# A change to a kernel

A Trainium2 kernel in raw Bass. Each change is traced through the code before it is run; then its result is given, and at the end why.

## The inputs

From the reference program:

~~~python
kernel_name = 'mk_early_fusion_embed_d1_tok_img768_r4_80bb74'
~~~

The reference program's inputs, by name, type and shape:

~~~text
x: float32 [32, 3, 96, 96]
x_txt: int32 [32, 32]
L0_tok_W: float32 [192, 3840]
L0_tok_b: float32 [192]
L0_tok_gamma: float32 [192]
L0_tok_beta: float32 [192]
L0_txt_weight: float32 [50257, 192]
L0_attn_qkv_w: float32 [576, 192]
L0_attn_qkv_b: float32 [576]
L0_attn_proj_w: float32 [192, 192]
L0_attn_proj_b: float32 [192]
L0_ffn_f_know: float32 [128, 192, 128]
L0_ffn_r_know: float32 [128, 128, 192]
L0_ffn_W_fk: float32 [192, 64]
L0_ffn_b_fk: float32 [64]
L0_ffn_W_rk: float32 [192, 64]
L0_ffn_b_rk: float32 [64]
L0_ffn_emb_fk: float32 [128, 64]
L0_ffn_emb_rk: float32 [128, 64]
~~~

## The kernel

This version passes the check below. Parts that the changes do not touch are left out, as marked.

~~~python
from contextlib import ExitStack
import numpy as np
import concourse.bass as bass
from concourse import mybir
F32 = mybir.dt.float32
BF16 = mybir.dt.bfloat16
I32 = mybir.dt.int32
U32 = mybir.dt.uint32
U16 = mybir.dt.uint16
ALU = mybir.AluOpType
ACT = mybir.ActivationFunctionType
AX = mybir.AxisListType
BATCH, CHANNELS, IMAGE, PATCH = 32, 3, 96, 16
D = 192
HALF = D // 2
HALO = 2 * (IMAGE // PATCH) + 2
GRID = IMAGE // PATCH
NPATCH = GRID * GRID
NTEXT = 32
S = NPATCH + NTEXT
T = BATCH * S
QUADS = BATCH // 4
BLOCK_F = 8 * 8 * CHANNELS
# ... lines 24 to 28 left out
TILES = 2 * FULL + 1
# ... lines 30 to 35 left out
P = 128
NT = T // P
HALVED = P // 2
PARTS = ((0, 9), (9, NT))
SPILLS = tuple((end - first) * P * K4 // HALVED for first, end in PARTS for r in range(2))
SPILL_AT = tuple(sum(SPILLS[:q]) for q in range(4))
PART_ROWS = tuple((NE + SPILLS[2 * g]) * HALVED for g in range(2))
PT = HEADS * (HD + 1)
FIRST, LAST = 4, 24
# ... lines 45 to 47 left out
GROUP = 4
PART_GROUPS = tuple(n // (GROUP * P) for n in PART_ROWS)
PART_MAIN = NE * HALVED // (GROUP * P)
# ... lines 51 to 57 left out
CHUNK = 8
# ... lines 59 to 65 stand in the diff
        def sb(name, shape, dt=F32):
            return ctx.enter_context(nc.sbuf_tensor(name, shape, dt))
        sem = {}
        def S_(name):
            sem[name] = ctx.enter_context(nc.semaphore(name))
        def dram(name, shape, dt=F32):
            return nc.dram_tensor(name, shape, dt, kind="Internal").ap()
        h0 = dram("h0", [T, D])
# ... lines 74 to 78 left out
        ident = sb("ident", [P, P])
# ... lines 80 to 85 left out
        eps_col = sb("eps_col", [P, 1])
        minus_half = sb("minus_half", [P, 1])
# ... lines 88 to 94 left out
        wa = early[:, 0:16 * D].rearrange("p (s d) -> p s d", d=D)
        wl = early[:, 16 * D:24 * D].rearrange("p (s d) -> p s d", d=D)
        wma = early[:, 24 * D:28 * D].rearrange("p (s d) -> p s d", d=D)
        wml = early[:, 28 * D:30 * D].rearrange("p (s d) -> p s d", d=D)
# ... lines 99 to 105 left out
        w_rt = sb("w_rt", [HALF, 2, P])
# ... lines 107 to 114 stand in the diff
        wp = sb("wp", [HALF, 2, D])
# ... lines 116 to 128 stand in the diff
        stat = sb("stat", [S, 8])
# ... lines 130 to 138 left out
        work = sb("work", [P, 2, TILES, S])
# ... lines 140 to 148 left out
        emb_s = sb("emb_s", [P, 2, DS])
# ... lines 150 to 155 stand in the diff
        t_xT = sb("t_xT", [HALF, 2, P])
# ... lines 157 to 191 left out
        m_flat.append(t_h[:, 2:4].rearrange("p a d -> p (a d)"))
        m_xT = [m[:, 0:2 * P].rearrange("p (c s) -> p c s", c=2) for m in m_flat]
        m_y = sb("m_y", [P, DEPTH, GROUP, D])
        m_yh = m_y[:].rearrange("p g t f -> p (g t f)")[:, 0:DEPTH * GROUP * R].rearrange("p (g t f) -> p g t f", g=DEPTH, t=GROUP)
# ... lines 196 to 208 stand in the diff
            "pt_mm", "pt_copied", "o_mm", "o_done", "ot_mm", "ot_copied", "proj_mm", "h1_done", "h1_out0", "h1_out1",
# ... lines 210 to 224 left out
            return b * 8 + (16 - 8 * par)
# ... lines 226 to 235 stand in the diff
            return not is_static(b) or lo <= b <= hi
# ... lines 237 to 250 left out
        def matrix_numbers(eng, q, jj):
            at = SPILL_AT[q] + (jj - PART_MAIN) * 2 * GROUP
# ... lines 253 to 259 left out
        class Steps:
            def __init__(self, eng, name, per_tile):
                self.eng, self.sem, self.per, self.at, self.base = eng, sem[name], per_tile, per_tile, 0
# ... lines 263 to 265 left out
            def done(self, ins):
                ins.then_inc(self.sem, 1)
                self.at += 1
            def wait(self):
                self.eng.wait_ge(self.sem, self.base + self.at)
        def logits_of(i):
            return bank[(2, 5, 6)[i % 3]][:, 0:2 * NE].rearrange("p (r n) -> p r n", r=2)
        h0_pairs = h0.rearrange("(q s) d -> q s d", s=S)
# ... lines 274 to 295 stand in the diff
            def load_residual(b, par):
# ... lines 297 to 304 stand in the diff
            sp.dma_start(wp[:], w_proj).then_inc(sem["biases_in"], 16)
            sp.dma_start(w_rt[:], w_route).then_inc(sem["biases_in"], 16)
            sp.dma_start(rt_b[:], route_bias).then_inc(sem["biases_in"], 16)
            sp.dma_start(emb_n[:], emb).then_inc(sem["biases_in"], 16)
# ... lines 309 to 323 stand in the diff
                sp.wait_ge(sem["h1_done"], b + 1)
                sp.dma_start(h1[bass.ds(b * S, S), :], h1b[:, par, :]).then_inc(sem[f"h1_out{par}"], 16)
            slots_x_flat = [rows.rearrange("(p s) d -> p (s d)", p=P) for rows in slots_x]
            slots_g_flat = [rows.rearrange("(p s) d -> p (s d)", p=P) for rows in slots_g]
# ... lines 328 to 334 left out
            def slot(b, m):
# ... lines 336 to 341 stand in the diff
                    for rows, width in zip(slots_x_flat + slots_g_flat, ZERO_X + ZERO_G):
# ... lines 343 to 356 stand in the diff
                    sp.wait_ge(sem["text_out"], 16 * 32)
                if is_static(b) and b == BATCH - 1:
# ... lines 359 to 369 left out
            sp.wait_ge(sem["slots_zeroed"], 4 * 16 * N_ZERO)
# ... lines 371 to 375 left out
            def load_rows(g, n):
# ... lines 377 to 380 left out
                at = first_order(g)[n] * GROUP * P
                sp.dma_start(m_x[:, d], slots_x[g][at:at + GROUP * P, :].rearrange("(p t) d -> p t d", p=P)).then_inc(sem[f"m_in{d}"], 16)
# ... lines 383 to 414 left out
            def load_sums(g, n):
# ... lines 416 to 419 left out
                rows = slots_g[g][n * GROUP * P:(n + 1) * GROUP * P, :]
# ... lines 421 to 442 left out
        def _(pool):
# ... lines 444 to 474 left out
            nc.gpsimd.iota(iota_t[:], pattern=[[1, max(SPILLS)]], base=0, channel_multiplier=0,
                           allow_small_or_imprecise_dtypes=True).then_inc(sem["consts"], 1)
            pool.wait_ge(sem["ids_in"], 16)
            for g in range(8):
                nc.gpsimd.indirect_dma_start(text[:, g, :], None, vocab,
                                             bass.IndirectOffsetOnAxis(ids[:, g:g + 1], 0)).then_inc(sem["text_in"], 16)
            def residual(b, par):
# ... lines 482 to 484 left out
                nc.gpsimd.tensor_tensor(hbp[:, par, :], hbr[:, par, :], row_b[0:S, 1, :], ALU.add).then_inc(sem["hbp_done"], 1)
            def spread(b, par):
# ... lines 487 to 489 left out
                for g in range(2):
                    last = nc.gpsimd.tensor_tensor(
                        qbd[:, g, 0:HH * S].rearrange("p (h s) -> p h s", h=HH), qk[:, par, g, :].unsqueeze(1).to_broadcast([HALF, HH, S]),
# ... lines 493 to 511 stand in the diff
                nc.gpsimd.tensor_tensor(mv[:, 4:5], mv[:, 0:1], minus_one[0:n, :], ALU.mult)
                nc.gpsimd.tensor_tensor(mv[:, 2:3], mv[:, 1:2], eps_col[0:n, :], ALU.add).then_inc(sem["ln_eps"], 1)
                pool.wait_ge(sem["ln_eps"], b + 1)
# ... lines 515 to 529 stand in the diff
                if runs(b, 1, BATCH):
                    pool.wait_ge(sem["gap_done"], b)
# ... lines 532 to 539 stand in the diff
                        pool.wait_ge(sem["exp_done"], b - 1)
                    nc.gpsimd.tensor_tensor(sc2[:], sc1[:, 1 - par], smax[:].unsqueeze(2).to_broadcast([P, TILES, S]),
                                            ALU.subtract).then_inc(sem["shifted"], 1)
                if runs(b, 0, BATCH - 3):
# ... lines 544 to 552 stand in the diff
                pool.wait_ge(sem["t_aggr"], i + 1)
                if i >= 2:
                    pool.wait_ge(sem["t_norm"], i - 1)
                nc.gpsimd.tensor_tensor(mv2[:, 1:2], mv2[:, 1:2], eps_col[:], ALU.add).then_inc(sem["t_eps"], 1)
                pool.wait_ge(sem["t_eps"], i + 1)
                nc.gpsimd.tensor_tensor(mv2[:, 2:3], mv2[:, 1:2], minus_half[:], ALU.pow).then_inc(sem["t_rstd"], 1)
                pool.wait_ge(sem["t_rstd"], i + 1)
                nc.gpsimd.tensor_scalar(mv2[:, 3:4], mv2[:, 0:1], mv2[:, 2:3], -1.0, ALU.mult, ALU.mult).then_inc(sem["t_shift"], 1)
# ... lines 561 to 570 left out
            def t_step(i):
# ... lines 572 to 575 left out
                if i == SEARCH:
                    pool.wait_ge(sem["slots_zeroed"], 4 * 16 * N_ZERO)
# ... lines 578 to 582 left out
            def fetch(r, i, src, width):
                if i >= DEPTH:
                    pool.wait_ge(sem[f"summed{r}"], i - DEPTH + 1)
                for k in range(K4):
                    nc.gpsimd.indirect_dma_start(g_in[:, i % DEPTH, k, 0:width], None, src,
                                                 bass.IndirectOffsetOnAxis(s_all[:, r - 1, i, k:k + 1], 0)).then_inc(sem[f"got{i % DEPTH}"], 16)
# ... lines 589 to 609 left out
        def _(act):
            def copy_xt(b, par):
                act.wait_ge(sem["xt_mm"], b + 1)
                if runs(b, 2, BATCH):
# ... lines 614 to 631 stand in the diff
                    last = nc.scalar.activation(qk[:, par, o, :], ps_front[0:HALF, (2 + o) * S:(3 + o) * S],
                                                ACT.Identity, bias=qk_b[:, o:o + 1])
                last.then_inc(sem["qk_copied"], 1)
            def copy_scores(b, par):
# ... lines 636 to 639 left out
                last = nc.scalar.activation(tru[:, par], ps_true[:, 0:TILES * S].rearrange("p (c s) -> p c s", s=S), ACT.Copy)
                last.then_inc(sem["score_copied"], 1)
            def scale(b, par):
# ... lines 643 to 645 left out
# ... lines 646 to 658 stand in the diff
# ... lines 659 to 661 left out
                nc.scalar.activation(pT[:, g, :], ps_pt[g][0:S, 0:SIDE], ACT.Copy).then_inc(sem["pt_copied"], 1)
            def slot(b, m):
# ... lines 664 to 670 left out
                if runs(b, 1, BATCH):
                    act.wait_ge(sem["topk"], b * 16)
                    nc.scalar.activation(work[:, 1 - par], work[:, 1 - par], ACT.Identity, bias=gap_col[:], scale=-GAP).then_inc(sem["gap_done"], 1)
# ... lines 674 to 677 left out
# ... lines 678 to 685 stand in the diff
                        act.wait_ge(sem["proj_mm"], b - 2)
                    nc.scalar.activation(oT[:], ps_front[0:HALF, 0:2 * S].rearrange("p (c s) -> p c s", c=2),
                                         ACT.Copy).then_inc(sem["ot_copied"], 1)
                if runs(b, 0, BATCH - 3):
# ... lines 690 to 697 stand in the diff
                act.wait_ge(sem["t_shift"], i + 1)
                nc.scalar.activation(xn_all[:, i, :], t_h[:, i % DEPTH, :], ACT.Identity, bias=t_mv[:, i % 2, 3:4],
                                     scale=t_mv[:, i % 2, 2:3]).then_inc(sem["t_norm"], 1)
            def t_turned(i):
# ... lines 702 to 704 left out
                nc.scalar.activation(t_xT[:], bank[0][0:HALF, 0:2 * P].rearrange("p (c s) -> p c s", c=2), ACT.Copy).then_inc(sem["t_xt"], 1)
            def t_query(i):
# ... lines 707 to 709 left out
                nc.scalar.activation(t_q[:], bank[7][:, 0:P], ACT.Identity, bias=rt_b[:, 0:1]).then_inc(sem["t_qd"], 1)
# ... lines 711 to 718 left out
            def t_placed(i):
                act.wait_ge(sem["t_pos"], i + 1)
                nc.scalar.activation(place[:, :, i], bank[3 + part_of(i)][:, 0:2 * NE].rearrange("p (r n) -> p r n", r=2), ACT.Copy).then_inc(sem["t_placed"], 1)
# ... lines 722 to 735 left out
            def keep_first(g, n):
# ... lines 737 to 740 left out
                for t in range(GROUP):
                    act.wait_ge(sem["m_mm0"], j * GROUP + t + 1)
                    for h in range(2):
                        rows = slice(h * HALVED, (h + 1) * HALVED)
# ... lines 745 to 747 left out
                at = first_order(g)[n] * GROUP * P
                act.dma_start(slots_h[g][at:at + GROUP * P, :].rearrange("(p t) d -> p t d", p=P), m_yh[:, d]).then_inc(sem[f"m_out{d}"], 16)
# ... lines 750 to 754 left out
            def keep_second(g, j):
# ... lines 756 to 758 left out
                for t in range(GROUP):
                    act.wait_ge(sem["m_mm1"], j * GROUP + t + 1)
                    for h in range(2):
                        rows = slice(h * HALVED, (h + 1) * HALVED)
# ... lines 763 to 767 left out
            for g in range(2):
                for j in range(FIRST_GROUP[g], FIRST_GROUP[g] + PART_GROUPS[g]):
# ... lines 770 to 800 stand in the diff
# ... lines 801 to 803 left out
                for c in range(2):
                    last = nc.tensor.transpose(ps_front[0:HALF, c * S:(c + 1) * S], xn[:, c * HALF:(c + 1) * HALF],
                                               ident[0:S, 0:S])
# ... lines 807 to 837 left out
            def turn_probs(b, par, g):
# ... lines 839 to 844 left out
                at = slice(32 * g, 32 * g + 32)
# ... lines 846 to 856 left out
            def turn_out(b):
                pe.wait_ge(sem["o_done"], b + 1)
                pe.wait_ge(sem["qk_copied"], b + 4 if runs(b, 0, BATCH - 4) else BATCH)
                for c in range(2):
                    last = nc.tensor.transpose(ps_front[0:HALF, c * S:(c + 1) * S], o[:, c * HALF:(c + 1) * HALF],
                                               ident[0:S, 0:S])
# ... lines 863 to 870 stand in the diff
                for g in range(2):
                    last = nc.tensor.matmul(ps_vp[0:S, D:2 * D], oT[:, g, :], wp[:, g, :], start=(g == 0), stop=(g == 1))
                last.then_inc(sem["proj_mm"], 1)
            pe.wait_ge(sem["consts"], 1)
# ... lines 875 to 895 stand in the diff
            def slot(b, m):
# ... lines 897 to 907 left out
                if attended:
# ... lines 909 to 919 stand in the diff
# ... lines 920 to 946 left out
            def t_position(i):
                first = PARTS[part_of(i)][0]
                at = bank[3 + part_of(i)][:, 0:2 * NE]
# ... lines 950 to 965 left out
            def sum_counts(g):
# ... lines 967 to 969 left out
                nc.tensor.matmul(bank[1][:, 2 * NE:2 * NE + 2], upper_in[:], ntile[:], start=True, stop=True).then_inc(sem["base_products"], 1)
# ... lines 971 to 1023 left out
            for g in range(2):
                for t in range(AHEAD):
                    turn_first(FIRST_GROUP[g], t)
                for n, jj in enumerate(first_order(g)):
                    if g == 0 and jj == LATE:
                        pe.wait_ge(sem["f_in1"], 16 * (CHUNKS - LATE))
                    if jj < PART_MAIN:
                        at = [(jj * GROUP + t) * 2 for t in range(GROUP)]
# ... lines 1032 to 1036 left out
            def turn_second(j, t):
# ... lines 1038 to 1042 left out
                nc.tensor.transpose(turn_bank[t][:, 0:P], m_h[:, d, t, :], ident[:]).then_inc(sem["m_turn1"], 1)
# ... lines 1044 to 1063 left out
            for g in range(2):
                for t in range(AHEAD):
                    turn_second(FIRST_GROUP[g], t)
                for jj in range(PART_GROUPS[g]):
                    if jj < PART_MAIN:
                        at = [(jj * GROUP + t) * 2 for t in range(GROUP)]
                        pairs = [[r_all[:, e:e + 2, :].rearrange("p e d -> p (e d)")] for e in at]
                    else:
                        e = matrix_numbers(mybir.EngineType.PE, 2 * g + 1, jj)
                        pairs = [[r_all[:, bass.ds(e[2 * t + h], 1), :].squeeze(1) for h in range(2)] for t in range(GROUP)]
                    second_product(g, FIRST_GROUP[g] + jj, pairs)
        @block.vector
        def _(dve):
# ... lines 1077 to 1082 stand in the diff
                plain()
                nc.vector.bn_aggr(tmv[:, 0:2], tstat[:, 0:6]).then_inc(sem["emb_aggr"], 1)
            def embed_scale(p):
                dve.wait_ge(sem["emb_rstd"], p + 1)
                nc.vector.tensor_scalar(tok[:], tok[:], tmv[:, 0:1], tmv[:, 3:4], ALU.subtract, ALU.mult).then_inc(sem["emb_norm"], 1)
# ... lines 1088 to 1103 left out
            def add_bias_v(b, par):
# ... lines 1105 to 1108 left out
                nc.vector.tensor_tensor(v[:, par, :, 0:HD], ps_vp[0:S, 0:D].rearrange("p (h c) -> p h c", h=HEADS),
                                        row_b[0:S, 0, :].rearrange("p (h c) -> p h c", h=HEADS), ALU.add).then_inc(sem["v_done"], 1)
            def take8(b, par, r):
                base = 16 * b + 4 * r
                halves = (range(0, FULL + 1), range(FULL + 1, TILES))
                for half in range(2):
                    if r > 0 or runs(b, 1, BATCH):
                        dve.wait_ge(sem["topk"], base - 1 + half)
# ... lines 1117 to 1120 left out
                for half in range(2):
                    dve.wait_ge(sem["topk"], base + 1 + half)
# ... lines 1123 to 1126 left out
            def finish(b, par):
# ... lines 1128 to 1131 left out
                nc.vector.tensor_tensor(h1b[:, par, :], ps_vp[0:S, D:2 * D], hbp[:, par, :], ALU.add).then_inc(sem["h1_done"], 1)
            nc.vector.memset(zero[:], 0.0).then_inc(sem["zeroed"], 1)
            nc.vector.memset(v[:], 1.0).then_inc(sem["zeroed"], 1)
            nc.vector.memset(ps_pred[HALVED:P, 2 * FULL * S:TILES * S], 0.0).then_inc(sem["zeroed"], 1)
# ... lines 1136 to 1148 stand in the diff
            dve.wait_ge(sem["emb_steps"], 1)
            nc.vector.tensor_reduce(emb_m[:, 0:2], emb_s[:], AX.X, ALU.add).then_inc(sem["emb_ss"], 1)
            dve.wait_ge(sem["emb_root"], 1)
            nc.vector.tensor_scalar(emb_m[:, 4:6], emb_m[:, 2:4], 1e-8, None, ALU.add).then_inc(sem["emb_steps"], 1)
# ... lines 1153 to 1155 left out
            for r in range(2):
                last = nc.vector.tensor_scalar(emb_s[:, r, :], emb_n[:, r, :], emb_m[:, 6 + r:7 + r], None, ALU.mult)
            last.then_inc(sem["emb_scaled"], 1)
            dve.wait_ge(sem["emb_flip"], 1)
# ... lines 1160 to 1171 stand in the diff
                take = runs(b, 0, BATCH - 1)
# ... lines 1173 to 1179 stand in the diff
                    add_bias_v(b - 1, 1 - par)
                if take:
# ... lines 1182 to 1192 stand in the diff
                    nc.vector.reciprocal(srec[:], attended_v[:, :, HD]).then_inc(sem["srec_done"], 1)
                if front:
                    quantise(b + 1, 1 - par)
                if attended:
# ... lines 1197 to 1199 left out
                    nc.vector.tensor_tensor(o[:].rearrange("p (h c) -> p h c", h=HEADS), attended_v[:, :, 0:HD],
                                            srec[:].unsqueeze(2).to_broadcast([S, HEADS, HD]), ALU.mult).then_inc(sem["o_done"], 1)
                if runs(b, 0, BATCH - 3):
                    norm(b + 2, par)
# ... lines 1204 to 1214 stand in the diff
            part_steps = [Steps(dve, f"base_steps{g}", 8) for g in range(2)]
            def take_counts(g):
# ... lines 1217 to 1219 left out
                st.done(nc.vector.tensor_copy(count[:, g], bank[3 + g][:, 0:2 * NE].rearrange("p (q n) -> p q n", q=2)))
# ... lines 1221 to 1356 left out
            def sum_back(r, i, width):
# ... lines 1358 to 1377 left out
                if r == 2:
                    st.wait()
                    dve.wait_ge(sem[f"res_in{i % 2}"], 16 * (i // 2 + 1))
                    nc.vector.tensor_tensor(g_sum[:, d, :], g_sum[:, d, :], t_h[:, i % 2, :], ALU.add).then_inc(sem["summed2"], 1)
# ... lines 1382 to 1405 left out
            beside(turned_second, 0, range(*PARTS[1]), first_sum)
# ... lines 1407 to 1413 stand in the diff
            L0_ffn_b_fk, L0_ffn_W_rk, L0_ffn_b_rk, L0_ffn_emb_fk, L0_ffn_emb_rk):
    n8 = IMAGE // 8
# ... lines 1416 to 1424 stand in the diff
        shifted[ra:ra + 2, ca:ca + 2] = w[s + 1]
    w_shift_a = shifted[:, :, :P].reshape(16, P, D).transpose(1, 0, 2)
    w_shift_l = shifted[:, :, P:].reshape(8, P, D).transpose(1, 0, 2)
    w_mid_a = w[0][:, :, :P].reshape(4, P, D).transpose(1, 0, 2)
    w_mid_l = np.concatenate([w[0][:, 1, P:], w[0][:, 0, P:]], axis=1).transpose(1, 0, 2)
    rows = lambda *v: np.broadcast_to(np.stack(v)[None], (P, len(v), D))
    split = lambda m: m.reshape(2, HALF, -1).transpose(1, 0, 2)
# ... lines 1432 to 1438 stand in the diff
        "w_route": split(np.concatenate([L0_ffn_W_fk, L0_ffn_W_rk], axis=1)),
        "route_bias": np.concatenate([L0_ffn_b_fk, L0_ffn_b_rk])[:, None],
        "emb": np.stack([L0_ffn_emb_fk, L0_ffn_emb_rk], axis=1),
    }
def kernel(**inputs):
# ... lines 1444 to 1449 left out
    for name in _INS:
        a = np.ascontiguousarray(laid[name])
        arrays[f"in_{name}"] = a
        args.append(nc.dram_tensor(f"in_{name}", a.shape, _mybir.dt.from_np(a.dtype), kind="ExternalInput").ap())
    args.append(nc.dram_tensor("out", (BATCH, S, D), F32, kind="ExternalOutput").ap())
# ... lines 1455 to 1457 left out
~~~

## The check

Each version is built for the chip and then run in the instruction-level simulator with its race detector on. The run must end, and the outputs must be finite and agree with the reference within bounds. A version can fail by a data race, a semaphore race, a deadlock, NaN or inf, wrong values, a read of memory that it has not written, or a refusal by the build. The simulator fills memory that was never written with NaN and refuses most reads of bytes that still belong to an earlier tile.

## Change 1, to the kernel above

~~~diff
--- before.py
+++ after.py
@@ -59,7 +59,23 @@
 CHUNKS = NE // CHUNK
 LATE = 13
 EARLY = 7
-def build(nc, a_x, l_x, text_ids, w_shift_a, w_shift_l, w_mid_a, w_mid_l, tok_vec, tok_bias, vocab,
+PATCH_TILES = BATCH * NPATCH // P
+CHUNKS_K = 24
+CHUNK_ORDER = (0, 1, 2, 3, 4, 7, 8, 11, 12, 13, 14, 15, 5, 6, 9, 10, *range(16, CHUNKS_K))
+PLAIN_CHUNKS = 12
+SUMMED_CHUNKS = 16
+EMBED_AT = {}
+for _n in range((PATCH_TILES - 2) * CHUNKS_K):
+    EMBED_AT.setdefault(_n // 8 if _n < 48 else 6 + (_n - 48) // 7, []).append((2 + _n // CHUNKS_K, _n % CHUNKS_K))
+NORM_AT = {max(b for b, work in EMBED_AT.items() if (t, CHUNKS_K - 1) in work) + 1: t for t in range(2, PATCH_TILES)}
+NORM_AT[0] = 1
+LAST_EMBED = max(EMBED_AT)
+def pieces(t):
+    for b in range(t * P // NPATCH, ((t + 1) * P - 1) // NPATCH + 1):
+        lo, hi = max(t * P, b * NPATCH), min((t + 1) * P, (b + 1) * NPATCH)
+        yield b, lo - b * NPATCH, lo - t * P, hi - lo
+STORED = tuple(sum(len(list(pieces(u))) for u in range(t + 1)) for t in range(PATCH_TILES))
+def build(nc, a_x, l_x, text_ids, w_shift_a, w_shift_l, w_mid_a, w_mid_l, tok_vec, vocab,
           w_qkv, qk_bias, row_vec, w_proj, f_know, r_know, w_route, route_bias, emb, out):
     ctx = ExitStack()
     with ctx:
@@ -107,8 +123,7 @@
         rt_b = sb("rt_b", [P, 1])
         emb_t = sb("emb_t", [P, 2 * NE])
         shared_from = (nc.sbuf_base + 31) // 32 * 32
-        tok_row = sb("tok_row", [P, 2, D])
-        tok_b = sb("tok_b", [HALF, 2])
+        tok_row = sb("tok_row", [P, 3, D])
         qkv = sb("qkv", [HALF, 2, 3 * D])
         qk_b = sb("qk_b", [HALF, 4])
         row_b = sb("row_b", [P, 2, D])
@@ -116,13 +131,10 @@
         emb_n = sb("emb_n", [P, 2, DS])
         zero = sb("zero", [P, max(ZERO_X)])
         ids = sb("ids", [P, 8], I32)
-        xa = sb("xa", [P, 4, HALO, HALO])
-        xl = sb("xl", [P, 4, HALO, HALO // 2])
-        tokT = sb("tokT", [HALF, 2, 4 * NPATCH])
-        tok = sb("tok", [2 * NPATCH, D])
-        tok2 = sb("tok2", [2 * NPATCH, D])
-        tstat = sb("tstat", [2 * NPATCH, 8])
-        tmv = sb("tmv", [2 * NPATCH, 4])
+        tok = sb("tok", [P, D])
+        tok2 = sb("tok2", [P, D])
+        tstat = sb("tstat", [P, 8])
+        tmv = sb("tmv", [P, 4])
         hb = sb("hb", [S, 2, D])
         hbr = sb("hbr", [S, 2, D])
         hbp = sb("hbp", [S, 2, D])
@@ -150,6 +162,7 @@
         emb_m = sb("emb_m", [P, 8])
         late_from = shared_from + LATE * CHUNK * 2 * R * 4
         assert nc.sbuf_base <= shared_from + EARLY * CHUNK * 2 * R * 4
+        xp = sb("xp", [P, 2, CHUNKS_K, P])
         sb("pad", [P, (late_from - nc.sbuf_base) // 4])
         t_stat = sb("t_stat", [P, 2, 8])
         t_mv = sb("t_mv", [P, 2, 4])
@@ -196,13 +209,14 @@
         bank = [ctx.enter_context(nc.psum_tensor(f"bank{i}", [P, 512], F32)) for i in range(8)]
         turn_bank = [bank[0], bank[1], bank[6], bank[7]]
         ps_pred, ps_true, ps_spare = bank[0], bank[2], bank[3]
-        ps_front, ps_vp, ps_eo = bank[4], bank[5], bank[7]
+        ps_front, ps_vp = bank[4], bank[5]
+        ps_eo = [bank[7][:, 0:D], bank[3][:, 0:D]]
         ps_pt = (bank[1], bank[6])
         ps_o = ps_pt[1]
         for name in (
-            "consts", "weights_in", "biases_in", "zeroed", "slots_zeroed", "ids_in", "text_in", "text_out",
+            "consts", "wa_in", "wm_in", "wl_in", "tok_in", "biases_in", "zeroed", "slots_zeroed", "ids_in", "text_in", "text_out",
             "c_memset", "c_select", "w_sum",
-            "x_in", "emb_mm", "emb_turned", "emb_copied", "emb_bias", "emb_stat", "emb_aggr", "emb_rstd", "emb_eps", "ln_eps", "ln_eps2", "emb_norm", "emb_gamma", "emb_done", "emb_out",
+            "xa_in0", "xa_in1", "xl_in0", "xl_in1", "emb_mm", "emb_copied", "emb_stat", "emb_aggr", "emb_rstd", "emb_eps", "ln_eps", "ln_eps2", "emb_norm", "emb_gamma", "emb_done", "emb_out",
             "hb_in0", "hb_in1", "hbr_in0", "hbr_in1", "ln_stat", "ln_aggr", "ln_rstd", "ln_done", "hbp_done", "xt_mm", "xt_copied", "qk_mm", "v_mm",
             "qk_copied", "qbd_done", "eqbd_done", "v_done", "score_mm", "score_copied",
             "topk", "dve_steps", "gap_done", "masked", "smax_done", "shifted", "exp_done", "srec_done",
@@ -226,10 +240,6 @@
         def slots_of(eng, slot):
             for b in range(BATCH + 1):
                 slot(b, b % 4)
-        def pair(b, m, ahead):
-            return (b - m % 2) // 2 + ahead
-        def quad(b, m, ahead):
-            return (b - m) // 4 + ahead
         def is_static(b):
             return isinstance(b, int)
         def runs(b, lo, hi):
@@ -274,22 +284,26 @@
         @block.sync
         def _(sp):
             sp.dma_start(ids[:], text_ids).then_inc(sem["ids_in"], 16)
-            def load_images(p):
-                sp.wait_ge(sem["emb_mm"], p)
-                sp.dma_start(xa[:], a_x[p] if is_static(p) else a_x[bass.ds(p, 1)].squeeze(0)).then_inc(sem["x_in"], 16)
-                sp.dma_start(xl[:], l_x[p] if is_static(p) else l_x[bass.ds(p, 1)].squeeze(0)).then_inc(sem["x_in"], 16)
-            load_images(0)
-            sp.dma_start(wa[:], w_shift_a).then_inc(sem["weights_in"], 16)
-            sp.dma_start(wl[:], w_shift_l).then_inc(sem["weights_in"], 16)
-            sp.dma_start(wma[:], w_mid_a).then_inc(sem["weights_in"], 16)
-            sp.dma_start(wml[:], w_mid_l).then_inc(sem["weights_in"], 16)
-            def store_patches(p):
-                sp.wait_ge(sem["emb_done"], p + 1)
-                for j in range(2):
-                    row = (2 * p + j) * S
-                    sp.dma_start(h0[bass.ds(row, NPATCH), :], tok2[j * NPATCH:(j + 1) * NPATCH, :]).then_inc(sem["emb_out"], 16)
+            def load_patches(t, part):
+                if t >= 2:
+                    sp.wait_ge(sem["emb_mm"], t - 1)
+                if part == 0:
+                    sp.dma_start(xp[:, t % 2, 0:16], a_x[t]).then_inc(sem[f"xa_in{t % 2}"], 16)
+                else:
+                    sp.dma_start(xp[:, t % 2, 16:CHUNKS_K], l_x[t]).then_inc(sem[f"xl_in{t % 2}"], 16)
+            load_patches(0, 0)
+            sp.dma_start(wa[:], w_shift_a).then_inc(sem["wa_in"], 16)
+            sp.dma_start(wma[:], w_mid_a).then_inc(sem["wm_in"], 16)
+            sp.dma_start(wml[:], w_mid_l).then_inc(sem["wm_in"], 16)
+            sp.dma_start(wl[:], w_shift_l).then_inc(sem["wl_in"], 16)
+            load_patches(0, 1)
+            sp.dma_start(tok_row[:], tok_vec).then_inc(sem["tok_in"], 16)
+            def store_patches(t):
+                sp.wait_ge(sem["emb_done"], t + 1)
+                for b, row, at, n in pieces(t):
+                    sp.dma_start(h0[b * S + row:b * S + row + n, :], tok2[at:at + n, :]).then_inc(sem["emb_out"], 16)
             def load_h0(b, par):
-                sp.wait_ge(sem["emb_out"], 32 * (b // 2 + 1) if is_static(b) else (b - par) * 16 + 32)
+                sp.wait_ge(sem["emb_out"], 16 * STORED[((b + 1) * NPATCH - 1) // P])
                 if runs(b, 2, BATCH):
                     sp.wait_ge(sem["ln_done"], b - 1)
                 sp.dma_start(hb[:, par, :], h0[bass.ds(b * S, S), :]).then_inc(sem[f"hb_in{par}"], 16)
@@ -297,8 +311,6 @@
                 if runs(b, 2, BATCH):
                     sp.wait_ge(sem["hbp_done"], b - 1)
                 sp.dma_start(hbr[:, par, :], h0[bass.ds(b * S, S), :]).then_inc(sem[f"hbr_in{par}"], 16)
-            sp.dma_start(tok_row[:], tok_vec).then_inc(sem["biases_in"], 16)
-            sp.dma_start(tok_b[:], tok_bias).then_inc(sem["biases_in"], 16)
             sp.dma_start(qkv[:], w_qkv).then_inc(sem["biases_in"], 16)
             sp.dma_start(qk_b[:], qk_bias).then_inc(sem["biases_in"], 16)
             sp.dma_start(row_b[:], row_vec).then_inc(sem["biases_in"], 16)
@@ -309,15 +321,17 @@
             def store_text(g):
                 for j in range(4):
                     sp.dma_start(h0_pairs[4 * g + j, NPATCH:S, :], text[32 * j:32 * j + 32, g, :]).then_inc(sem["text_out"], 16)
+            load_patches(1, 0)
+            load_patches(1, 1)
             sp.wait_ge(sem["text_in"], 16 * 8)
             for g in range(4):
                 store_text(g)
-            load_images(1)
             store_patches(0)
             sp.wait_ge(sem["text_out"], 16 * 16)
             load_h0(0, 0)
             load_h0(1, 1)
-            store_patches(1)
+            load_patches(2, 0)
+            load_patches(2, 1)
             load_h0(2, 0)
             sp.wait_ge(sem["zeroed"], 5)
             def store_h1(b, par):
@@ -336,6 +350,8 @@
                 par = m % 2
                 if runs(b, 0, BATCH - 1):
                     load_residual(b, par)
+                if b == 0:
+                    store_patches(1)
                 if par == 0 and runs(b, 0, BATCH - 4):
                     load_h0(b + 3, 1)
                 if runs(b, 2, BATCH - 3):
@@ -343,14 +359,17 @@
                         sp.dma_start(rows[:, bass.ds((b - 2) * width, width)], zero[:, 0:width]).then_inc(sem["slots_zeroed"], 16)
                 if runs(b, 3, BATCH + 1):
                     store_h1(b - 3, 1 - par)
-                if m == 0 and runs(b, 0, BATCH - 12):
-                    load_images(quad(b, m, 2))
-                if par == 1 and runs(b, 0, BATCH - 5):
-                    store_patches(pair(b, m, 2))
+                if b in NORM_AT and NORM_AT[b] + 2 < PATCH_TILES:
+                    load_patches(NORM_AT[b] + 2, 0)
+                    load_patches(NORM_AT[b] + 2, 1)
                 if par == 1 and runs(b, 0, BATCH - 4):
                     load_h0(b + 3, 0)
+                if b in NORM_AT and b > 0:
+                    store_patches(NORM_AT[b])
                 if is_static(b) and b < FIRST:
                     store_text(4 + b)
+                if b == LAST:
+                    sp.wait_ge(sem["emb_mm"], PATCH_TILES)
                 if is_static(b) and LAST <= b < LAST + LATE - EARLY:
                     load_f(EARLY + b - LAST)
                 if is_static(b) and b == FIRST - 1:
@@ -493,19 +512,17 @@
                         head_mask[:].unsqueeze(2).to_broadcast([HALF, HH, S]), ALU.mult)
                 last.then_inc(sem["qbd_done"], 1)
             def embed_rstd(p):
-                n = 2 * NPATCH
                 pool.wait_ge(sem["emb_aggr"], p + 1)
-                nc.gpsimd.tensor_tensor(tmv[:, 2:3], tmv[:, 1:2], eps_col[0:n, :], ALU.add).then_inc(sem["emb_eps"], 1)
+                nc.gpsimd.tensor_tensor(tmv[:, 2:3], tmv[:, 1:2], eps_col[:], ALU.add).then_inc(sem["emb_eps"], 1)
                 pool.wait_ge(sem["emb_eps"], p + 1)
-                nc.gpsimd.tensor_tensor(tmv[:, 3:4], tmv[:, 2:3], minus_half[0:n, :], ALU.pow).then_inc(sem["emb_rstd"], 1)
+                nc.gpsimd.tensor_tensor(tmv[:, 3:4], tmv[:, 2:3], minus_half[:], ALU.pow).then_inc(sem["emb_rstd"], 1)
             def embed_affine(p):
-                n = 2 * NPATCH
                 pool.wait_ge(sem["emb_norm"], p + 1)
-                nc.gpsimd.tensor_tensor(tok[:], tok[:], tok_row[0:n, 0, :], ALU.mult).then_inc(sem["emb_gamma"], 1)
+                nc.gpsimd.tensor_tensor(tok[:], tok[:], tok_row[:, 0, :], ALU.mult).then_inc(sem["emb_gamma"], 1)
                 pool.wait_ge(sem["emb_gamma"], p + 1)
-                if runs(p, 1, BATCH):
-                    pool.wait_ge(sem["emb_out"], p * 32)
-                nc.gpsimd.tensor_tensor(tok2[:], tok[:], tok_row[0:n, 1, :], ALU.add).then_inc(sem["emb_done"], 1)
+                if p >= 1:
+                    pool.wait_ge(sem["emb_out"], 16 * STORED[p - 1])
+                nc.gpsimd.tensor_tensor(tok2[:], tok[:], tok_row[:, 1, :], ALU.add).then_inc(sem["emb_done"], 1)
             def rstd(b):
                 n = mv.shape[0]
                 pool.wait_ge(sem["ln_aggr"], b + 1)
@@ -515,15 +532,14 @@
                 nc.gpsimd.tensor_tensor(mv[:, 3:4], mv[:, 2:3], minus_half[0:n, :], ALU.pow).then_inc(sem["ln_eps2"], 1)
                 pool.wait_ge(sem["ln_eps2"], b + 1)
                 nc.gpsimd.tensor_tensor(mv[:, 5:6], mv[:, 4:5], mv[:, 3:4], ALU.mult).then_inc(sem["ln_rstd"], 1)
+            pool.wait_ge(sem["tok_in"], 16)
+            embed_rstd(0)
+            embed_affine(0)
             pool.wait_ge(sem["emb_ss"], 1)
             nc.gpsimd.tensor_tensor(emb_m[:, 2:4], emb_m[:, 0:2], half_cols[:], ALU.pow).then_inc(sem["emb_root"], 1)
-            pool.wait_ge(sem["biases_in"], 16 * 9)
-            embed_rstd(0)
-            embed_affine(0)
+            pool.wait_ge(sem["biases_in"], 16 * 7)
             rstd(0)
             spread(0, 0)
-            embed_rstd(1)
-            embed_affine(1)
             rstd(1)
             def slot(b, m):
                 par = m % 2
@@ -532,8 +548,12 @@
                     if runs(b, 3, BATCH):
                         pool.wait_ge(sem["pt_mm"], 2 * b - 4)
                     nc.gpsimd.tensor_tensor(sc1[:, 1 - par], work[:, 1 - par], tru[:, 1 - par], ALU.add).then_inc(sem["masked"], 1)
+                if b == 0:
+                    embed_rstd(1)
                 if runs(b, 0, BATCH - 2):
                     spread(b + 1, 1 - par)
+                if b == 0:
+                    embed_affine(1)
                 if runs(b, 1, BATCH):
                     pool.wait_ge(sem["smax_done"], b)
                     if runs(b, 2, BATCH):
@@ -544,9 +564,9 @@
                     rstd(b + 2)
                 if runs(b, 1, BATCH):
                     residual(b - 1, 1 - par)
-                if par == 1 and runs(b, 0, BATCH - 5):
-                    embed_rstd(pair(b, m, 2))
-                    embed_affine(pair(b, m, 2))
+                if b in NORM_AT and b > 0:
+                    embed_rstd(NORM_AT[b])
+                    embed_affine(NORM_AT[b])
             slots_of(pool, slot)
             def t_rstd(i):
                 mv2 = t_mv[:, i % 2, :]
@@ -614,18 +634,6 @@
                     act.wait_ge(sem["v_mm"], b - 1)
                 nc.scalar.activation(xnT[:, par], ps_front[0:HALF, 0:2 * S].rearrange("p (c s) -> p c s", c=2),
                                      ACT.Copy).then_inc(sem["xt_copied"], 1)
-            def embed_bias(p):
-                act.wait_ge(sem["emb_mm"], p + 1)
-                if runs(p, 1, QUADS):
-                    act.wait_ge(sem["emb_turned"], 2 * p)
-                for e in range(2):
-                    last = nc.scalar.activation(tokT[:, e, :], ps_eo[0:HALF, e * 4 * NPATCH:(e + 1) * 4 * NPATCH],
-                                                ACT.Identity, bias=tok_b[:, e:e + 1])
-                last.then_inc(sem["emb_bias"], 1)
-            def embed_copy(p):
-                act.wait_ge(sem["emb_turned"], p + 1)
-                act.wait_ge(sem["emb_done"], p)
-                nc.scalar.activation(tok[:], ps_vp[0:2 * NPATCH, D:2 * D], ACT.Copy).then_inc(sem["emb_copied"], 1)
             def copy_qk(b, par):
                 act.wait_ge(sem["qk_mm"], b + 1)
                 for o in range(4):
@@ -646,13 +654,10 @@
                 nc.scalar.activation(xn[:], hb[:, par, :], ACT.Identity, bias=mv[:, 5:6], scale=mv[:, 3:4]).then_inc(sem["ln_done"], 1)
             act.wait_ge(sem["consts"], 1)
             nc.scalar.activation(smax[:, 0:1], minus_one[:], ACT.Identity, bias=eps_col[:], scale=1.0)
-            act.wait_ge(sem["biases_in"], 16 * 9)
-            embed_bias(0)
-            embed_copy(0)
+            act.wait_ge(sem["biases_in"], 16 * 7)
             scale(0, 0)
             copy_xt(0, 0)
             copy_qk(0, 0)
-            embed_copy(1)
             copy_scores(0, 0)
             scale(1, 1)
             def copy_pt(b, g):
@@ -678,8 +683,6 @@
                 if runs(b, 1, BATCH):
                     act.wait_ge(sem["shifted"], b)
                     nc.scalar.activation(sc1[:, 1 - par], sc2[:], ACT.Exp, scale=SCALE).then_inc(sem["exp_done"], 1)
-                if par == 1 and runs(b, 0, BATCH - 5):
-                    embed_copy(pair(b, m, 2))
                 if attended:
                     act.wait_ge(sem["ot_mm"], b - 1)
                     if runs(b, 3, BATCH + 1):
@@ -690,8 +693,6 @@
                     scale(b + 2, par)
                 if front:
                     copy_scores(b + 1, 1 - par)
-                if m == 0 and runs(b, 0, BATCH - 8):
-                    embed_bias(quad(b, m, 1))
             slots_of(act, slot)
             def t_norm(i):
                 act.wait_ge(sem[f"t_in{i % DEPTH}"], 16 * (i // DEPTH + 1))
@@ -770,31 +771,24 @@
                     keep_second(g, j)
         @block.tensor
         def _(pe):
-            def embed(p, k):
+            def embed(t, k):
                 if k == 0:
-                    pe.wait_ge(sem["x_in"], (p + 1) * 32)
-                    pe.wait_ge(sem["emb_bias"], p)
-                e = k // 2
-                half = ps_eo[0:HALF, e * 4 * NPATCH:(e + 1) * 4 * NPATCH]
-                for a in range(2 * (k % 2), 2 * (k % 2) + 2):
-                    for c in range(4):
-                        nc.tensor.matmul(half, wa[:, 4 * a + c, e * HALF:(e + 1) * HALF],
-                                         xa[:, :, a:a + 2 * GRID - 1:2, c:c + 2 * GRID - 1:2],
-                                         start=(a == 0 and c == 0), stop=False)
-                    for c in range(2):
-                        last = nc.tensor.matmul(half, wl[:, 2 * a + c, e * HALF:(e + 1) * HALF],
-                                                xl[:, :, a:a + 2 * GRID - 1:2, c:c + GRID],
-                                                start=False, stop=(a == 3 and c == 1))
-                if k == 3:
+                    pe.wait_ge(sem[f"xa_in{t % 2}"], 16 * (t // 2 + 1))
+                    if t >= 2:
+                        pe.wait_ge(sem["emb_copied"], t - 1)
+                if t == 0 and k == 0:
+                    pe.wait_ge(sem["wa_in"], 16)
+                if t == 0 and k == PLAIN_CHUNKS:
+                    pe.wait_ge(sem["w_sum"], 1)
+                if t == 0 and k == SUMMED_CHUNKS:
+                    pe.wait_ge(sem["w_sum"], 2)
+                if k == SUMMED_CHUNKS:
+                    pe.wait_ge(sem[f"xl_in{t % 2}"], 16 * (t // 2 + 1))
+                c = CHUNK_ORDER[k]
+                last = nc.tensor.matmul(ps_eo[t % 2], xp[:, t % 2, c, :], wa[:, c, :] if c < 16 else wl[:, c - 16, :],
+                                        start=(k == 0), stop=(k == CHUNKS_K - 1))
+                if k == CHUNKS_K - 1:
                     last.then_inc(sem["emb_mm"], 1)
-            def embed_turn(p, q, second):
-                pe.wait_ge(sem["emb_bias"], q + 1)
-                if runs(p, 1, BATCH):
-                    pe.wait_ge(sem["emb_copied"], p)
-                for e in range(2):
-                    last = nc.tensor.transpose(ps_vp[0:2 * NPATCH, D + e * HALF:D + (e + 1) * HALF],
-                                               tokT[:, e, second * 2 * NPATCH:(second + 1) * 2 * NPATCH], ident[0:HALF, 0:HALF])
-                last.then_inc(sem["emb_turned"], 1)
             def turn_norm(b):
                 pe.wait_ge(sem["ln_done"], b + 1)
                 if runs(b, 1, BATCH):
@@ -863,8 +857,6 @@
                 last.then_inc(sem["ot_mm"], 1)
             def project_out(b, m):
                 pe.wait_ge(sem["ot_copied"], b + 1)
-                if m % 2 == 1 and runs(b, 0, BATCH - 7):
-                    pe.wait_ge(sem["emb_copied"], pair(b, m, 4))
                 if is_static(b) and b >= BATCH - 2:
                     pe.wait_ge(sem["v_done"], BATCH)
                     pe.wait_ge(sem["h1_done"], b)
@@ -875,21 +867,21 @@
             pe.wait_ge(sem["zeroed"], 5)
             for n in range(WARM):
                 nc.tensor.matmul(ps_spare[:], ones_b[:], zero[:, 0:256].bitcast(BF16), start=True, stop=True)
-            pe.wait_ge(sem["w_sum"], 1)
-            for k in range(4):
+            for k in range(CHUNKS_K):
                 embed(0, k)
-            pe.wait_ge(sem["biases_in"], 16 * 9)
+            for k in range(10):
+                embed(1, k)
+            pe.wait_ge(sem["biases_in"], 16 * 7)
             pe.wait_ge(sem["emb_scaled"], 1)
             nc.tensor.transpose(bank[5][:, 0:P], emb_s[:].rearrange("p r d -> p (r d)"), ident[:]).then_inc(sem["emb_flip"], 1)
             pe.wait_ge(sem["emb_ready"], 1)
-            embed_turn(0, 0, 0)
-            embed(1, 0)
             turn_norm(0)
             queries_keys(0, 0)
-            embed_turn(1, 0, 1)
-            embed(1, 1)
+            for k in range(10, 16):
+                embed(1, k)
             scores(0, 0)
-            embed(1, 2)
+            for k in range(16, CHUNKS_K):
+                embed(1, k)
             def keep_busy():
                 for n in range(10):
                     nc.tensor.matmul(ps_spare[:], ones_b[:], zero[:, 0:256].bitcast(BF16), start=True, stop=True)
@@ -909,11 +901,9 @@
                     attend(b - 2, par)
                 if runs(b, 0, BATCH - 1):
                     values(b, par)
-                if par == 1 and runs(b, 0, BATCH - 5):
-                    embed_turn(pair(b, m, 2), quad(b, m, 1), m // 2)
-                if runs(b, 0, BATCH - 8):
-                    embed(quad(b, m, 1 if m == 0 else 2), (m + 3) % 4)
-                if is_static(b) and BATCH - 8 < b < BATCH:
+                for t, k in EMBED_AT.get(b, ()):
+                    embed(t, k)
+                if LAST_EMBED < b < BATCH:
                     keep_busy()
                 if attended:
                     turn_out(b - 2)
@@ -1077,6 +1067,10 @@
             def plain():
                 dve.sem_inc(sem["dve_steps"], 1)
             def embed_norm(p):
+                dve.wait_ge(sem["emb_mm"], p + 1)
+                if p >= 1:
+                    dve.wait_ge(sem["emb_done"], p)
+                nc.vector.tensor_tensor(tok[:], ps_eo[p % 2], tok_row[:, 2, :], ALU.add).then_inc(sem["emb_copied"], 1)
                 dve.wait_ge(sem["emb_copied"], p + 1)
                 nc.vector.bn_stats(tstat[:, 0:6], tok[:]).then_inc(sem["emb_stat"], 1)
                 dve.wait_ge(sem["emb_stat"], p + 1)
@@ -1136,13 +1130,20 @@
             nc.vector.memset(ps_true[HALVED:P, 2 * FULL * S:TILES * S], 0.0).then_inc(sem["zeroed"], 1)
             nc.vector.memset(qbd[:, :, HH * S:SIDE], 0.0).then_inc(sem["zeroed"], 1)
             dve.wait_ge(sem["zeroed"], 5)
-            dve.wait_ge(sem["weights_in"], 16 * 4)
+            dve.wait_ge(sem["wa_in"], 16)
+            dve.wait_ge(sem["wm_in"], 16 * 2)
             for a in range(2):
-                nc.vector.tensor_tensor(wa[:, 5 + 4 * a:7 + 4 * a, :], wa[:, 5 + 4 * a:7 + 4 * a, :], wma[:, 2 * a:2 * a + 2, :], ALU.add)
+                last = nc.vector.tensor_tensor(wa[:, 5 + 4 * a:7 + 4 * a, :], wa[:, 5 + 4 * a:7 + 4 * a, :], wma[:, 2 * a:2 * a + 2, :], ALU.add)
+            last.then_inc(sem["w_sum"], 1)
+            dve.wait_ge(sem["wl_in"], 16)
+            for a in range(2):
                 nc.vector.tensor_tensor(wl[64:P, 2 + 2 * a, :], wl[64:P, 2 + 2 * a, :], wml[64:P, a, :], ALU.add)
                 last = nc.vector.tensor_tensor(wl[0:64, 3 + 2 * a, :], wl[0:64, 3 + 2 * a, :], wml[0:64, a, :], ALU.add)
             last.then_inc(sem["w_sum"], 1)
-            dve.wait_ge(sem["biases_in"], 16 * 9)
+            dve.wait_ge(sem["tok_in"], 16)
+            embed_norm(0)
+            embed_scale(0)
+            dve.wait_ge(sem["biases_in"], 16 * 7)
             nc.vector.memset(emb_t[:], 0.0).then_inc(sem["fresh"], 1)
             nc.vector.memset(count[:], 0.0).then_inc(sem["fresh"], 1)
             nc.vector.tensor_tensor(emb_s[:], emb_n[:], emb_n[:], ALU.mult).then_inc(sem["emb_steps"], 1)
@@ -1160,12 +1161,8 @@
             dve.wait_ge(sem["fresh"], 2)
             nc.vector.tensor_copy(emb_t[0:DS, 0:NE], bank[5][0:DS, 0:P])
             nc.vector.tensor_copy(emb_t[DS:P, NE:2 * NE], bank[5][DS:P, 0:P]).then_inc(sem["emb_ready"], 1)
-            embed_norm(0)
-            embed_scale(0)
             norm(0, 0)
             quantise(0, 0)
-            embed_norm(1)
-            embed_scale(1)
             norm(1, 1)
             def slot(b, m):
                 par = m % 2
@@ -1173,7 +1170,7 @@
                 front = runs(b, 0, BATCH - 2)
                 back = runs(b, 1, BATCH)
                 attended = runs(b, 2, BATCH + 1)
-                embeds = par == 1 and runs(b, 0, BATCH - 5)
+                embeds = b in NORM_AT and b > 0
                 if runs(b, 3, BATCH + 1):
                     finish(b - 3, 1 - par)
                 if back:
@@ -1182,11 +1179,15 @@
                     dve.wait_ge(sem["score_copied"], b + 1)
                     plain()
                     take8(b, par, 0)
+                if b == 0:
+                    embed_norm(1)
                 if back:
                     dve.wait_ge(sem["masked"], b)
                     nc.vector.tensor_reduce(smax[:], sc1[:, 1 - par], AX.X, ALU.max).then_inc(sem["smax_done"], 1)
                 if take:
                     take8(b, par, 1)
+                if b == 0:
+                    embed_scale(1)
                 if attended:
                     attended_v = ps_o[0:S, 0:PT].rearrange("p (h c) -> p h c", h=HEADS)
                     dve.wait_ge(sem["o_mm"], b - 1)
@@ -1204,11 +1205,11 @@
                 if take:
                     take8(b, par, 2)
                 if embeds:
-                    embed_norm(pair(b, m, 2))
+                    embed_norm(NORM_AT[b])
                 if take:
                     take8(b, par, 3)
                 if embeds:
-                    embed_scale(pair(b, m, 2))
+                    embed_scale(NORM_AT[b])
                 if is_static(b) and b == BATCH + 1:
                     finish(b - 2, par)
             slots_of(dve, slot)
@@ -1407,7 +1408,7 @@
             beside(turned_second, 1, range(*PARTS[0]), output)
             for i in range(*PARTS[1]):
                 output(i)
-_INS = ["a_x", "l_x", "text_ids", "w_shift_a", "w_shift_l", "w_mid_a", "w_mid_l", "tok_vec", "tok_bias", "vocab",
+_INS = ["a_x", "l_x", "text_ids", "w_shift_a", "w_shift_l", "w_mid_a", "w_mid_l", "tok_vec", "vocab",
         "w_qkv", "qk_bias", "row_vec", "w_proj", "f_know", "r_know", "w_route", "route_bias", "emb"]
 def lay_out(x, x_txt, L0_tok_W, L0_tok_b, L0_tok_gamma, L0_tok_beta, L0_txt_weight, L0_attn_qkv_w,
             L0_attn_qkv_b, L0_attn_proj_w, L0_attn_proj_b, L0_ffn_f_know, L0_ffn_r_know, L0_ffn_W_fk,
@@ -1416,9 +1417,10 @@
     blocks = x.reshape(BATCH, CHANNELS, n8, 8, n8, 8).transpose(3, 5, 1, 0, 2, 4).reshape(BLOCK_F, BATCH, n8, n8)
     ring = [(i - 1) % n8 for i in range(HALO)]
     blocks = blocks[:, :, ring][:, :, :, ring]
-    quads = blocks.reshape(BLOCK_F, QUADS, 4, HALO, HALO).transpose(1, 0, 2, 3, 4)
-    a_x = quads[:, :P]
-    l_x = np.concatenate([quads[:, P:, :, :, 0::2], quads[:, P:, :, :, 1::2]], axis=1)
+    at = lambda a, c: blocks[:, :, a:a + 2 * GRID - 1:2, c:c + 2 * GRID - 1:2].reshape(BLOCK_F, PATCH_TILES, P)
+    a_x = np.stack([at(a, c)[:P] for a in range(4) for c in range(4)], axis=2).transpose(1, 0, 2, 3)
+    l_x = np.stack([np.concatenate([at(a, c)[P:], at(a, c + 1)[P:]], axis=0) for a in range(4) for c in (0, 2)],
+                   axis=2).transpose(1, 0, 2, 3)
     w = L0_tok_W.reshape(D, 5, 2, 8, 2, 8, CHANNELS).transpose(1, 2, 4, 3, 5, 6, 0).reshape(5, 2, 2, BLOCK_F, D)
     shifted = np.zeros((4, 4, BLOCK_F, D), w.dtype)
     for s, (ra, ca) in enumerate([(2, 2), (2, 0), (0, 2), (0, 0)]):
@@ -1432,7 +1434,7 @@
     return {
         "a_x": a_x, "l_x": l_x, "text_ids": x_txt.astype(np.int32).reshape(8, P).T,
         "w_shift_a": w_shift_a, "w_shift_l": w_shift_l, "w_mid_a": w_mid_a, "w_mid_l": w_mid_l,
-        "tok_vec": rows(L0_tok_gamma, L0_tok_beta), "tok_bias": L0_tok_b.reshape(2, HALF).T, "vocab": L0_txt_weight,
+        "tok_vec": rows(L0_tok_gamma, L0_tok_beta, L0_tok_b), "vocab": L0_txt_weight,
         "w_qkv": split(L0_attn_qkv_w.T), "qk_bias": L0_attn_qkv_b[:2 * D].reshape(4, HALF).T,
         "row_vec": rows(L0_attn_qkv_b[2 * D:], L0_attn_proj_b), "w_proj": split(L0_attn_proj_w.T),
         "f_know": L0_ffn_f_know.reshape(NE, HALF, 2 * R).transpose(1, 0, 2), "r_know": L0_ffn_r_know.transpose(1, 0, 2),
~~~

### Trace

1. Hunks in order.
- Constants: `CHUNK_ORDER`, `EMBED_AT`, `NORM_AT`, `pieces`, `STORED`; `tok_bias` leaves the arguments.
- SBUF: `tok_row` grows to 3 rows; `tok_b`, `xa`, `xl`, `tokT` go; `tok`, `tok2`, `tstat`, `tmv` get 128 partitions; `xp` is added before `pad`.
- PSUM: `ps_eo` becomes bank 7 and bank 3, 192 columns each.
- Semaphores: `x_in`, `weights_in`, `emb_turned`, `emb_bias` go; `wa_in`, `wm_in`, `wl_in`, `tok_in`, `xa_in*`, `xl_in*` come.
- SP: `load_patches`, piecewise `store_patches`, new `emb_out` counts, a wait at `LAST`.
- Pool: affine on 128 rows, new slot positions. ACT: embed copies removed. PE: `embed(t, k)`, no `embed_turn`, `keep_busy` condition.
- DVE: `embed_norm` reads PSUM, split weight sums, slot positions. Host: new `a_x`, `l_x`, `tok_vec`.

2. Schedule numbers. `PATCH_TILES` = 32*36/128 = 9. Tiles 2..8 give 168 chunks: 48 at 8 per slot (slots 0-5), 120 at 7 per slot (slots 6-23), so `LAST_EMBED` = 23. Last chunks n = 23, 47, 71, 95, 119, 143, 167 fall in slots 2, 5, 9, 12, 16, 19, 23. Thus `NORM_AT` = {0:1, 3:2, 6:3, 10:4, 13:5, 17:6, 20:7, 24:8}. No key collides.

3. Host layout. `at(a, c)` takes 6 by 6 of the 14 by 14 ring (largest index 3+10 = 13) and becomes [192, 9, 128], image-major. `a_x[t]` is [128, 16, 128], matching `xp[:, t % 2, 0:16]`; chunk 4a+c agrees with `wa`. `l_x` puts column c on partitions 0-63 and c+1 on 64-127; `w_shift_l` reshapes (4,4,64,D) to (8,128,D), the same order. The bias, formerly applied in `tokT`, is now `tok_row[:, 2, :]`, third in `rows(...)`. Values agree.

4. Matmul operands: `xp` chunk [128,128] stationary, weights [128,192] moving, output [128,192] fp32, 768 B in one bank. The first has `start`, the 24th `stop`. Can another group clear bank 3 in the middle? `WARM` writes `ps_spare` (bank 3) before tile 0 on the same engine; the Trainium skill's TensorE page says matmuls complete in program order. The printed `keep_busy` call runs only for b in 24..31, after the last tile. Bank 7 has no other printed writer in the slots. Closed.

5. Does `keep_busy` in slot 24 overwrite tile 7 in bank 3 while DVE reads it? PE waits only `emb_copied` >= 7 for tile 8, which covers tiles 0..6. DVE reads tile 7 in its slot 20. PE's slot 23 runs `turn_out(21)`, waiting `o_done` >= 22, produced in DVE slot 23. DVE itself waited for `emb_copied` >= 8 inside `embed_norm(7)` before that. Ordered.

6. Bank reuse generally: `embed(t,0)` waits `emb_copied` >= t-1, so tile t-2 is read. Tile 3 (PE slot 3) needs tile 1 (DVE slot 0); tile 4 (slot 6) needs tile 2 (slot 3); tile 5 (slot 9) tile 3 (6); tile 6 (12) tile 4 (10); tile 7 (16) tile 5 (13); tile 8 (19) tile 6 (17). No inversion and no conflict.

7. `xp` buffers: a load of t waits `emb_mm` >= t-1. Loads 3..8 are in SP slots 0, 3, 6, 10, 13, 17; the freeing tiles end in the prologue and PE slots 2, 5, 9, 12, 16; uses begin in slots 3, 6, 9, 12, 16, 19. The semaphores are per parity and per part, so tile t+2 cannot fill tile t's count: the later load waits for its matmuls.

8. Weights. The first 12 of `CHUNK_ORDER` avoid 5, 6, 9, 10; k = 12 waits `w_sum` >= 1 and k = 16 waits >= 2. DVE waits `wa_in` 16, `wm_in` 32 (two DMAs, full count), then `wl_in`. The increment on the second `wa` sum covers the first, because the VectorE queue is strict FIFO. PE meanwhile reads disjoint chunks.

9. `emb_out`. `pieces(0)` covers images 0..3, so `STORED[0]` = 4. `store_patches(t+1)` needs `emb_done` >= t+2, which Pool grants only after `emb_out` reaches 16*STORED[t]; later stores cannot fill an earlier count. `load_h0(b+3)` in slot b: image 3 (slot 0) needs tile 1, stored just before it; image 7 (slot 4) tile 2 (3); 10 (7) tile 3 (6); 14 (11) tile 4 (10); 17 (14) tile 5 (13); 21 (18) tile 6 (17); 24 (21) tile 7 (20); 28 (25) tile 8 (24). All precede.

10. Deadlock at the start? SP queues tile 0, weights, `tok_vec`, seven biases (`qkv`, `qk_b`, `row_b`, `wp`, `w_rt`, `rt_b`, `emb_n` = 16*7) and tile 1 with no wait on compute. DVE sums weights, then `embed_norm(0)`; Pool runs `embed_rstd(0)` and `embed_affine(0)` before `emb_ss`, as DVE orders them. PE's wait for `emb_scaled` follows ten chunks of tile 1, none needing DVE. SP's `store_patches(0)` then feeds `load_h0(0)`.

11. Slot 0: SP waits `emb_done` >= 2. Pool does `embed_rstd(1)`, `spread(1)`, `embed_affine(1)`; DVE does `embed_norm(1)` after the first `take8` and `embed_scale(1)` after the second, needing only `emb_rstd` >= 2, which Pool gives before `spread`. `hb` for images 1 and 2 was loaded before slot 0, so no printed link returns to SP. `spread`'s own waits are left out. On Pool and DVE the later `NORM_AT` slots have the old order, now also on even slots.

12. `tok`, `tok2`, `tmv`: DVE overwrites `tok` after `emb_done` >= p; Pool overwrites `tok2` after the stores land; `tmv` is handed over by `emb_aggr` and `emb_rstd`. The DVE add has one PSUM input, legal by the PSUM page.

13. Removed waits. `project_out` lost its `emb_copied` wait, which protected the turned patches in bank 5. Is `finish(b-1)` still ordered? `project_out(b)` needs `ot_copied`, hence `o_done` >= b+1 from DVE slot b+2, after `finish(b-1)` and `add_bias_v(b+1)` in that slot. Closed. `emb_flip`'s read of bank 5 is closed by `emb_ready`.

14. Space: the assert puts the base at or below the `EARLY` limit, and the shared set shrinks. `xp` takes 24576 B of the `EARLY` to `LATE` gap of 6*8*2*R*4 = 384R B; R >= 64 suffices, but its line is left out. Chunks 7.. overwrite `xp` from slot 24, after `emb_mm` >= 9. `pad` keeps `late_from` fixed.

15. Semaphores grow by four names; the total is not printed. `plain` still increments `dve_steps`, with fewer embed calls; no printed line waits on it.

16. No fault was met. The riskiest new access is bank 3 shared by tile 7 and `keep_busy`, closed by `turn_out`'s wait on `o_done`. What remains open is left-out lines (R, semaphore total, `spread`). The forecast is a pass.

Verdict before the run: it passes the check (chance of passing: 80 in 100).

### Result

The version passed the check. It also gave the right result on a Trainium2 chip.

## Why change 1 passed

A near version failed with a data race:

~~~text
PsumBankConflict: PSUM bank conflict (core 0): PE WRITE(bank7) and the earlier DVE READ(bank7) both use PSUM bank 7, partitions 0-31, and nothing orders them: the earlier instruction is DVE instruction #12 and engine PE is only synchronized with DVE instructions through #11.
Prior Instruction I-13740 : DVE TensorTensor wait:S[emb_mm]>=1 out=[dt.float32@tok_set:[[192, 128], [1, 192]]] in=[dt.float32@bank7_set:[[512, 128], [1, 192]], dt.float32@tok_row_set+384:[[576, 128], [1, 192]]] op=AluOpType.add  update:S[emb_copied]++1
[cut]
~~~

From that version to this one:

~~~diff
--- before.py
+++ after.py
@@ -211,5 +211,5 @@
         ps_pred, ps_true, ps_spare = bank[0], bank[2], bank[3]
         ps_front, ps_vp = bank[4], bank[5]
-        ps_eo = [bank[7][:, 256 * d:256 * d + D] for d in range(2)]
+        ps_eo = [bank[7][:, 0:D], bank[3][:, 0:D]]
         ps_pt = (bank[1], bank[6])
         ps_o = ps_pt[1]
~~~

The place most easily broken is the hand-over of the embed accumulators between TensorE and VectorE. In the prologue PE issues `embed(0, k)` and at once `embed(1, k)`, whose only reuse guard, `if t >= 2: pe.wait_ge(sem["emb_copied"], t - 1)`, does nothing for tile 1. So tile 1 may be written while DVE reads tile 0 in `nc.vector.tensor_tensor(tok[:], ps_eo[p % 2], ...)`.

`ps_eo = [bank[7][:, 0:D], bank[3][:, 0:D]]` keeps this right: the two tiles lie in different banks, and from tile 2 on the wait frees the buffer of tile t-2.

The near version put both buffers in bank 7, at columns 0 and 256. Its message names a PE write to bank 7 and DVE instruction #12, `I-13740`, which waits `emb_mm` >= 1, reads bank 7 and increments `emb_copied`: the read of tile 0. The cut message does not print the PE instruction; likely it is a matmul of tile 1. The columns are disjoint, yet the conflict stands.

The deciding rule, in the message and in the Trainium skill's PSUM page, goes by bank and partitions, not by address: two engines must not touch one bank × quadrant unordered.

The trace in hindsight. The forecast was right. Steps 4 and 6 decided it: separate banks, and the `emb_copied` wait that frees tile t-2. Step 6 tabulated tiles 3 to 8 and did not spell out the unguarded overlap of tile 1's matmuls with the read of tile 0, which only the two banks make safe. Steps 11, 14 and 15 rested on left-out lines (`spread`'s waits, R, the semaphore total); the pass settles the space, the semaphore count and the absence of a deadlock at slot 0. The correct chip run agrees with that.

To carry over. When a change double-buffers a matmul accumulator so that TensorE fills one buffer while VectorE reads the other, check that the buffers lie in different PSUM banks; disjoint columns of one bank on the same partitions still collide.
